# A change to a kernel

A Trainium2 kernel in raw Bass. Each change is traced through the code before it is run; then its result is given, and at the end why.

## The inputs

From the reference program:

~~~python
kernel_name = 'mk_seq_postln_d1_jaxref_r4_c45933'
_drawn_inputs = setup_inputs
def setup_inputs(seed: int=0):
    np.random.seed(seed)
    _w = jnp.asarray
    def _L0_attn_setup():
        import jax, jax.numpy as jnp
        import numpy as np
        K_FACTOR = 0.5
        key = jax.random.key(seed)
        k1, k2, k3, k4 = jax.random.split(key, 4)
        B, S, H, I = (1, 512, 1024, 2752)
        x = jax.random.normal(k1, (B, S, H), dtype=jnp.float32)
        w_gate = jax.random.normal(k2, (I, H), dtype=jnp.float32) * 0.02
        w_up = jax.random.normal(k3, (I, H), dtype=jnp.float32) * 0.02
        w_down = jax.random.normal(k4, (H, I), dtype=jnp.float32) * 0.02
        return {'x': x, 'w_gate': w_gate, 'w_up': w_up, 'w_down': w_down}
    _L0_attn_in = _L0_attn_setup()
    def _L0_ffn_setup():
        import jax, jax.numpy as jnp
        import numpy as np
        LORA_SCALING = 1.0 / 2.0
        def _qlora_linear(x, wq, A, B):
            w = jnp.tile(wq, (1, 4))
            base = x @ w.T
            lora = x @ A.T @ B.T
            return base + lora * LORA_SCALING
        key = jax.random.key(seed)
        ks = jax.random.split(key, 10)
        d, h, r = (1024, 2752, 2)
        return {'x': jax.random.normal(ks[0], (16, 1, d), dtype=jnp.float32), 'w1q': jax.random.normal(ks[1], (h, d // 4), dtype=jnp.float32) * 0.02, 'a1': jax.random.normal(ks[2], (r, d), dtype=jnp.float32) * 0.02, 'b1': jax.random.normal(ks[3], (h, r), dtype=jnp.float32) * 0.02, 'w3q': jax.random.normal(ks[4], (h, d // 4), dtype=jnp.float32) * 0.02, 'a3': jax.random.normal(ks[5], (r, d), dtype=jnp.float32) * 0.02, 'b3': jax.random.normal(ks[6], (h, r), dtype=jnp.float32) * 0.02, 'w2q': jax.random.normal(ks[7], (d, h // 4), dtype=jnp.float32) * 0.02, 'a2': jax.random.normal(ks[8], (r, h), dtype=jnp.float32) * 0.02, 'b2': jax.random.normal(ks[9], (d, r), dtype=jnp.float32) * 0.02}
    _L0_ffn_in = _L0_ffn_setup()
    _d = {'L0_attn_x': _L0_attn_in['x'], 'L0_attn_w_gate': _L0_attn_in['w_gate'], 'L0_attn_w_up': _L0_attn_in['w_up'], 'L0_attn_w_down': _L0_attn_in['w_down'], 'L0_ffn_w1q': _L0_ffn_in['w1q'], 'L0_ffn_a1': _L0_ffn_in['a1'], 'L0_ffn_b1': _L0_ffn_in['b1'], 'L0_ffn_w3q': _L0_ffn_in['w3q'], 'L0_ffn_a3': _L0_ffn_in['a3'], 'L0_ffn_b3': _L0_ffn_in['b3'], 'L0_ffn_w2q': _L0_ffn_in['w2q'], 'L0_ffn_a2': _L0_ffn_in['a2'], 'L0_ffn_b2': _L0_ffn_in['b2']}
    _x0 = _d['L0_attn_x']
    _d['L0_attn_x'] = jax.random.normal(jax.random.fold_in(jax.random.key(seed), 1), (2, 1024, 1024), dtype=_x0.dtype)
    del _x0
    return _d
def setup_inputs(seed=0):
    import zlib
    import numpy as np
    out = dict(_drawn_inputs(seed))
    spreads = {}
    factors = {'L0_ffn_a1': 8.0,
     'L0_ffn_b1': 8.0,
     'L0_ffn_a3': 8.0,
     'L0_ffn_b3': 8.0,
     'L0_ffn_a2': 8.0,
     'L0_ffn_b2': 8.0}
    for name, (base, spread) in spreads.items():
        noise = np.random.default_rng([zlib.crc32(name.encode()), seed]).standard_normal(out[name].shape)
        drawn = base * np.exp(spread * noise) if base else spread * noise
        out[name] = jnp.asarray(drawn.astype(out[name].dtype))
    for name, factor in factors.items():
        out[name] = (out[name] * factor).astype(out[name].dtype)
    return out
~~~

## The kernel

This version passes the check below. Parts that the changes do not touch are left out, as marked.

~~~python
from contextlib import ExitStack
import concourse.bass as bass
from concourse import mybir
F32 = mybir.dt.float32
F32R = mybir.dt.float32r
I8 = mybir.dt.int8
I16 = mybir.dt.int16
I32 = mybir.dt.int32
ALU = mybir.AluOpType
ACT = mybir.ActivationFunctionType
AX = mybir.AxisListType
RMAX = bass.bass_isa.ReduceOp.max
P = 128
TOK, H, I = 2048, 1024, 2752
TB = 512
NB = TOK // TB
NT = TB // P
KH = H // P
CW = 344
# ... lines 20 to 26 left out
EPS = 1e-5
# ... lines 28 to 32 left out
IQ = I // Q4
CQ = -(-IQ // P)
# ... lines 35 to 37 left out
R = 2
LORA = 0.5
STEPS = (CQ - 1) * Q4 + Q4 // 2
IB = (CQ - 1) * Q4 * P + Q4 // 2 * PAIR
LR = 96
# ... lines 43 to 48 left out
def steps_of(c):
    return Q4 if c < CQ - 1 else Q4 // 2
def place(m):
    c = m // Q4
    return c, m - Q4 * c, rows_of(c)
class Steps:
# ... lines 55 to 60 left out
    def done(self):
        self.eng.wait_ge(self.sem, self.base + self.n)
    def done_apart(self, passed):
        self.done()
        self.eng.sem_inc(passed, 1)
# ... lines 66 to 72 left out
def program(nc, xT, xtok, wg, wu, wd, w13, w2, a13, a2, b1, b3, b2, out):
    x1 = nc.dram_tensor("x1", (NB, P, NT, H), F32, kind="Internal").ap()
    with ExitStack() as ctx:
# ... lines 76 to 131 left out
        mv = sb("mv", [P, NT, 2], F32, 4)
        ve = sb("ve", [P, NT], F32, 4)
        mhalf = sb("mhalf", [P, NT], F32, 4)
        rstd = sb("rstd", [P, NT], F32, 4)
        nbias = sb("nbias", [P, NT], F32, 4)
# ... lines 137 to 144 left out
        w2h = put("w2h", [P, CQ, H], F32R)
        b13 = put("b13", [P, IB], F32R)
        b2s = put("b2s", [P, H], F32R)
        a2s = put("a2s", [P, STEPS, 2 * R], F32R)
        a2raw = put("a2raw", [P, STEPS, R], F32)
        a13s = put("a13s", [P, KH, 2 * R], F32)
        keep = put("keep", [P, 2], F32)
        t2s = put("t2s", [P, TB], F32R)
        assert over["at"] <= at["hTh"]
        over["at"] = at["xTh"]
        w2l = put("w2l", [P, CQ, H], F32R)
        w2_in_place = sb("w2_in_place", [P, CQ, H], F32, 4, offset=at["w2l"])
# ... lines 157 to 171 left out
        h2h = put("h2h", [P, 2, TB], F32R)
        h2l = put("h2l", [P, 2, TB], F32R)
# ... lines 174 to 184 left out
        hqh = put("hqh", [P, CQ, TB], F32R)
        hql = put("hql", [P, CQ, TB], F32R)
        assert over["at"] <= at["junkd"]
        banks = [bank(f"bank{i}") for i in range(8)]
# ... lines 189 to 193 left out
        hi_done, lo_done, pe_used = sem("hi_done"), sem("lo_done"), sem("pe_used")
# ... lines 195 to 201 left out
        x_in, ve_ready, rstd_ready, nb_ready, norm_done, x1_out = (
            sem("x_in"), sem("ve_ready"), sem("rstd_ready"), sem("nb_ready"), sem("norm_done"), sem("x1_out"))
# ... lines 204 to 207 left out
        x1t_done, x1t_ready, t1_done, l_ready = sem("x1t_done"), sem("x1t_ready"), sem("t1_done"), sem("l_ready")
        gg_done, uu_done, s_done, h_done, f_done = (
            sem("gg_done"), sem("uu_done"), sem("s_done"), sem("h_done"), sem("f_done"))
        hh_done, hl_done, t2_done, t2_ready = sem("hh_done"), sem("hl_done"), sem("t2_done"), sem("t2_ready")
        qh_done, ql_done, e_done, e_evac, y_in, out_done = (
            sem("qh_done"), sem("ql_done"), sem("e_done"), sem("e_evac"), sem("y_in"), sem("out_done"))
        passed_dve, passed_pool, passed_pe, passed_sp = (
            sem("passed_dve"), sem("passed_pool"), sem("passed_pe"), sem("passed_sp"))
# ... lines 216 to 221 stand in the diff
        def landed(base, i):
            return 4 * base + 16 * (i // 4) + 16
        def free_g(i, b, first):
            return (used_base(b, first) + i - 4 + 1) if (i >= 4 or not first) else None
        def free_d(i, base):
            return base + i - 4 + 1
        def free_u(i, base, first):
            if first or i >= 4:
# ... lines 230 to 232 left out
        def _(sp):
            def load(slot, dst, src, free):
                if free is not None:
                    sp.wait_ge(pe_used, free)
                sp.sem_inc(passed_sp, 1)
                sp.dma_start(dst, src).then_inc(raw_in[slot], 16)
            def load_gu_piece(w, chunk, i, free):
                c, s = i % 4 * 2 * CW, slice(i % 4 * 2 * CW, (i % 4 + 1) * 2 * CW)
                load(i % 4, w_in_place[:, s],
                     w[bass.ds(chunk, 1), :, c:c + 2 * CW].rearrange("o p n -> (o p) n"), free)
            def load_head(b, base, first):
                for i in range(4):
                    for k in (2 * i, 2 * i + 1):
                        if not first:
                            sp.wait_ge(pe_used, base - 4 + i + 1)
                        sp.sem_inc(passed_sp, 1)
# ... lines 249 to 261 left out
            def load_d(base, meanwhile=None):
                def piece(c, d, free, rows=P):
                    s = slice(d % 4 * 512, (d % 4 + 1) * 512)
# ... lines 265 to 267 left out
                if meanwhile is not None:
# ... lines 269 to 276 left out
            def x_tiles(b1, used):
                sp.wait_ge(pe_used, used)
                sp.sem_inc(passed_sp, 1)
                sp.dma_start(y[:, :, :], xtok[bass.ds(b1, 1), :, :, :].rearrange("o p t h -> (o p) t h"))\
# ... lines 281 to 300 left out
            def load_b():
                sp.wait_ge(b_zero, 1)
                for g in range(3):
                    for i, (src, c0) in enumerate(((b1, 0), (b3, 0), (b2, IB), (b2, IB))):
                        r0 = 32 * g + R * (i % 2)
                        sp.dma_start(braw[r0:r0 + R, c0:c0 + src.shape[1]], src).then_inc(b_in, 16)
            def load_xa(b, tiles=range(NT)):
                sp.wait_ge(x1_out, 16 * NT * (b + 1))
                for t in tiles:
                    if t >= 2 or not (isinstance(b, int) and b == 0):
                        sp.wait_ge(x1t_done, NT * b + t - 1)
                    sp.sem_inc(passed_sp, 1)
                    sp.dma_start(xa[:, t % 2, :], x1[bass.ds(b, 1), :, t, :].rearrange("o p h -> (o p) h"))\
                        .then_inc(xa_in[t % 2], 16)
            def load_13(b, chunks):
                base = USED2 + NW13 * b
                for c in chunks:
                    first = isinstance(b, int) and b == 0
                    for i in range(4):
                        w, k = i // 2, i % 2
                        s, m = (c % 2) * 4 + i, steps_of(c) * rows_of(c)
                        if first and c < 2:
                            if c == i == 0:
                                sp.wait_ge(b_ready, 4)
                                sp.wait_ge(pe_used, down_done_with("w13h", "hTh"))
                        else:
                            sp.wait_ge(pe_used, base + 4 * (c - 1))
                        sp.sem_inc(passed_sp, 1)
                        sp.wait_ge(hi_done, base + 4 * (c - 1) + i + 1)
                        sp.sem_inc(passed_sp, 1)
                        sp.dma_start(w13_in_place[:, s, 0:m], w13[c, w, k, :, 0:m])\
                            .then_inc(raw_in[i], 16)
            def load_y(b):
                sp.wait_ge(x1_out, 16 * NT * NB)
                if isinstance(b, int) and b == 0:
                    pass
                else:
                    sp.wait_ge(out_done, 16 * NT * b)
                sp.sem_inc(passed_sp, 1)
# ... lines 340 to 345 left out
            load_13(0, range(2, CQ))
            load_y(0)
            with sp.Fori(1, NB) as b:
                load_13(b, (0,))
                load_xa(b)
                load_13(b, range(1, CQ))
                load_y(b)
            sp.wait_ge(out_done, 16 * NT * NB)
        @block.gpsimd
        def _(pool):
# ... lines 356 to 361 left out
            nc.gpsimd.memset(mhalf[:], -0.5).then_inc(pool_s, 1)
# ... lines 363 to 368 left out
            def low_gu_piece(n, i):
                s = slice((i % 4) * 2 * CW, (i % 4 + 1) * 2 * CW)
# ... lines 371 to 383 left out
            def low_d(base):
                def one(n, d, rows):
                    s = slice((d % 4) * 512, (d % 4 + 1) * 512)
                    low(n, wh[0:rows, s], wl[0:rows, s], w_in_place[0:rows, s])
                for d in range(4):
                    one(base + d, d, rows_in(NC - 1 - d // 2))
                with pool.Fori(1, ND // 4) as g:
                    for d in range(4):
                        one(base + 4 * g + d, d, P)
            def flagged(b):
# ... lines 394 to 402 stand in the diff
                low_gu_piece(NG + i, i)
            for j in range(NJ):
                for t in range(NT):
                    if j < NJ - 2:
                        low_gu_piece(NG + 4 * (j + 2) + t, t)
                    w = w0[:, j, t, :]
                    pool.wait_ge(u0_copied, 4 * j + t + 1)
                    nc.gpsimd.tensor_tensor(w, w, s0[:, j, t, :], ALU.mult).then_inc(w0_ready, 1)
            flagged(0)
            with pool.Fori(1, NB) as b:
# ... lines 413 to 420 left out
                inv_std(b - 1)
                low_gu(base_u, 4)
            for d in range(ND):
                sl = slice((d % 4) * 512, (d % 4 + 1) * 512)
                rows = rows_in(NC - 1 - d // 2)
                low(LAST_D + d, wh[0:rows, sl], wl[0:rows, sl], w_in_place[0:rows, sl])
                if d == 4:
# ... lines 428 to 430 left out
                    nc.gpsimd.affine_select(out=keep[:, 0:1], in_=keep[:, 0:1], compare_op=ALU.is_ge, fill=0.0,
                                            base=R - 1, pattern=[[0, 1]], channel_multiplier=-1).then_inc(keep_ready, 1)
                    nc.gpsimd.affine_select(out=keep[:, 1:2], in_=keep[:, 1:2], compare_op=ALU.is_ge, fill=0.0,
                                            base=-R, pattern=[[0, 1]], channel_multiplier=1).then_inc(keep_ready, 1)
                    nc.gpsimd.memset(t2s[0:LR, :].bitcast(F32), 0.0).then_inc(keep_ready, 1)
                if d == 19:
                    pool.wait_ge(pe_used, down_done_with("braw", "hTl"))
                    nc.gpsimd.memset(braw[0:LR, :], 0.0).then_inc(b_zero, 1)
                if d == 28:
                    pool.wait_ge(pe_used, max(down_done_with("lg", "hTh"), down_done_with("lu", "hTl")))
                    nc.gpsimd.memset(lg[0:LR, :].bitcast(F32), 0.0).then_inc(keep_ready, 1)
                    nc.gpsimd.memset(lu[0:LR, :].bitcast(F32), 0.0).then_inc(keep_ready, 1)
                if d >= ND - NW2:
                    e = d - (ND - NW2)
                    c, sl, rows = e // 2, slice((e % 2) * 512, (e % 2 + 1) * 512), rows_of(e // 2)
                    pool.wait_ge(w2_hi, e + 1)
                    less(w2h[0:rows, c, sl], w2l[0:rows, c, sl], w2_in_place[0:rows, c, sl], w2_lo)
            def low_13(b, c, i):
                s, m = (c % 2) * 4 + i, steps_of(c) * rows_of(c)
                low(USED2 + NW13 * b + 4 * c + i, w13h[:, s, 0:m], w13l[:, s, 0:m], w13_in_place[:, s, 0:m])
            def steps_2(b, last):
                def low_h(m):
                    rows = place(m)[2]
                    pool.wait_ge(hh_done, STEPS * b + m + 1)
                    nc.gpsimd.tensor_tensor(h2l[0:rows, m % 2, :], h2[0:rows, m % 2, :],
                                            h2h[0:rows, m % 2, :].bitcast(F32), ALU.subtract).then_inc(hl_done, 1)
                def low_q(c):
                    rows = rows_of(c)
                    pool.wait_ge(qh_done, CQ * b + c + 1)
                    nc.gpsimd.tensor_tensor(hql[0:rows, c, :], fold[0:rows, :], hqh[0:rows, c, :].bitcast(F32),
                                            ALU.subtract).then_inc(ql_done, 1)
                for m in range(STEPS):
                    c, q, _ = place(m)
                    if c < CQ - 1:
# ... lines 465 to 468 left out
                    if m:
                        low_h(m - 1)
                    if q == 0 and c:
                        low_q(c - 1)
                    if m == 5:
                        inv_std(NB + b - 1)
                low_h(STEPS - 1)
                low_q(CQ - 1)
            for i in range(4):
                low_13(0, 0, i)
            steps_2(0, False)
# ... lines 480 to 486 stand in the diff
            def high(count, slot, hi, piece):
                act.wait_ge(raw_in[slot], count)
                nc.scalar.copy(hi, piece).then_inc(hi_done, 1)
            def high_gu_piece(count, i):
                s = slice((i % 4) * 2 * CW, (i % 4 + 1) * 2 * CW)
                high(count, i % 4, wh[:, s], w_in_place[:, s])
            def high_d(base, d):
                rows = rows_in(NC - 1 - d // 2)
                s = slice((d % 4) * 512, (d % 4 + 1) * 512)
# ... lines 496 to 501 left out
            def evac(b, j, p, base):
                for t in range(NT):
                    if t < NT - 1:
                        act.wait_ge(g_done, 3 * NJ * b + 3 * j + t + 1)
                    else:
                        act.wait_ge(pe_used, base + 4 * j + 4)
                    if isinstance(b, int) and b == 0:
                        dst = s0[:, bass.ds(j, 1), t, :].rearrange("p o n -> p (o n)")
                    else:
                        dst = v[:, t, bass.ds(j * CW, CW)]
                    nc.scalar.activation(dst, banks[4 * p + t][:, 0:CW], ACT.Silu)\
# ... lines 513 to 530 left out
            def search(b, piece, fourth=True):
                for r in range(ROUNDS):
# ... lines 533 to 542 left out
                    act.sem_inc(signs, 1)
                    if fourth:
                        piece()
            def turned(b, j, p):
                for m, c in enumerate(SETS[j]):
                    act.wait_ge(t_done, NC * b + c + 1)
                    if c == YC and not (isinstance(b, int) and b == 0):
                        act.wait_ge(x1_out, 16 * NT * b)
                    rows = rows_in(c)
                    nc.scalar.copy(hTh[0:rows, c, :], banks[4 * p + m][0:rows, :]).then_inc(t_hi, 1)
# ... lines 553 to 566 left out
            def norm(b1, n, dst, sent):
                act.wait_ge(nb_ready, n + 1)
                for t in range(NT):
                    norm_tile(t)
                for t in range(NT):
                    send_tile(n, t, b1, dst, sent)
            def norm_tile(t):
                nc.scalar.activation(y[:, t, :], y[:, t, :], ACT.Identity, scale=rstd[:, t:t + 1],
                                     bias=nbias[:, t:t + 1]).then_inc(norm_done, 1)
            def send_tile(n, t, b1, dst, sent):
                act.wait_ge(norm_done, NT * n + t + 1)
                act.dma_start(dst[bass.ds(b1, 1), :, t, :].rearrange("o p h -> (o p) h"), y[:, t, :])\
                    .then_inc(sent, 16)
# ... lines 580 to 585 left out
            def copy_u(j, t):
                if t < NT - 1:
                    act.wait_ge(u_done, 3 * j + t + 1)
                else:
                    act.wait_ge(pe_used, NG + 4 * j + 4)
                nc.scalar.copy(w0[:, j, t, :], banks[4 * (j % 2) + t][:, 0:CW]).then_inc(u0_copied, 1)
# ... lines 592 to 625 left out
            for d in range(3, ND):
                high_d(last_d, d)
                if d == 29:
                    act.wait_ge(b_in, 16 * 12)
                    nc.scalar.mul(b13[0:LR, :], braw[0:LR, 0:IB], LORA).then_inc(b_ready, 1)
                    nc.scalar.mul(b2s[0:LR, :], braw[0:LR, IB:IB + H], LORA).then_inc(b_ready, 1)
                if d >= ND - NW2 - 2 and d < ND - 2:
# ... lines 633 to 635 left out
                    c, sl, rows = e // 2, slice((e % 2) * 512, (e % 2 + 1) * 512), rows_of(e // 2)
                    act.wait_ge(w2_raw[e], 16)
                    nc.scalar.copy(w2h[0:rows, c, sl], w2_in_place[0:rows, c, sl]).then_inc(w2_hi, 1)
            def high_13(b, c, i):
                s, m = (c % 2) * 4 + i, steps_of(c) * rows_of(c)
                high(4 * (USED2 + NW13 * b) + 16 * (c + 1), i, w13h[:, s, 0:m], w13_in_place[:, s, 0:m])
            def turned_x(b, t):
                act.wait_ge(x1t_done, NT * b + t + 1)
                if not (isinstance(b, int) and b == 0 and t == 0):
                    act.wait_ge(t1_done, NT * b + t)
                    act.wait_ge(l_fold, NT * b + t)
                for i in range(2):
                    nc.scalar.copy(x1T[:, 4 * i:4 * i + 4, :].rearrange("p k t -> p (k t)"), banks[5 + i][:, :])\
                        .then_inc(x1t_ready, 1)
            def steps_2(b, last, before):
                def high_h(m):
                    rows = place(m)[2]
                    act.wait_ge(h_done, STEPS * b + m + 1)
                    if m >= 2:
                        act.wait_ge(t2_done, STEPS * b + m - 1)
                    nc.scalar.copy(h2h[0:rows, m % 2, :], h2[0:rows, m % 2, :]).then_inc(hh_done, 1)
                def high_q(c):
                    rows = rows_of(c)
                    act.wait_ge(f_done, CQ * b + c + 1)
                    nc.scalar.copy(hqh[0:rows, c, :], fold[0:rows, :]).then_inc(qh_done, 1)
                for m in range(STEPS):
                    c, q, rows = place(m)
                    if c < CQ - 1:
# ... lines 664 to 667 left out
                    act.wait_ge(gg_done, STEPS * b + m + 1)
                    if m >= 2:
                        act.wait_ge(h_done, STEPS * b + m - 1)
                    nc.scalar.activation(sg[0:rows, m % 2, :], banks[2 * (m % 2)][0:rows, :], ACT.Silu).then_inc(s_done, 1)
# ... lines 672 to 676 left out
                    if m == 8:
                        act.wait_ge(nb_ready, NB + b)
                    if 0 <= t < NT and m % 2 == 0:
                        norm_tile(t)
                    elif 0 <= t < NT:
                        send_tile(NB + b - 1, t, *before)
                high_h(STEPS - 1)
                high_q(CQ - 1)
            for i in range(4):
                high_13(0, 0, i)
            for t in range(NT):
                turned_x(0, t)
            steps_2(0, False, (NB - 1, x1, x1_out))
            for t in range(NT):
                turned_x(1, t)
            with act.Fori(1, NB - 1) as b:
                steps_2(b, False, (b - 1, out, out_done))
# ... lines 694 to 700 stand in the diff
            es = Steps(dve, exact_s)
            EXACT = 2 + 31 * (5 + NT) + NT + 1 + NT * (1 + 7 * NJ)
            V = nc.vector
            dve.sem_inc(g_freed, 8)
            dve.sem_inc(u_freed, 8)
            dve.wait_ge(consts, 2)
            def step(ins):
                st.mark(ins)
            def take_gate_0():
                with dve.Fori(0, NJ) as j:
                    st.loop(j, NT)
                    for t in range(NT):
                        dve.wait_ge(g_freed, 8 + 4 * j + t + 1)
                        s = s0[:, bass.ds(j, 1), t, :].rearrange("p o n -> p (o n)")
                        step(V.scalar_tensor_tensor(out=v[:, t, bass.ds(j * CW, CW)], in0=s, scalar=-1.0, in1=s,
                                                    op0=ALU.mult, op1=ALU.max, accum_out=mags[:, t, bass.ds(j, 1)]))
                    st.end(NT, NJ)
            def take_gate(b):
                with dve.Fori(0, NJ // 2) as jj:
                    st.loop(jj, 16)
                    for q in range(2):
                        for t in range(NT):
                            dve.wait_ge(g_freed, 8 + 4 * NJ * b + 8 * jj + 4 * q + t + 1)
                            s = v[:, t, bass.ds((2 * jj + q) * CW, CW)]
                            step(V.tensor_scalar(sgn[:, t, bass.ds((2 * jj + q) * CW, CW)], s, 0.0, 2.0,
                                                 ALU.is_ge, ALU.mult))
                            st.done()
                            step(V.scalar_tensor_tensor(out=s, in0=s, scalar=-1.0, in1=s, op0=ALU.mult, op1=ALU.max,
                                                        accum_out=mags[:, t, bass.ds(2 * jj + q, 1)]))
                    st.end(16, NJ // 2)
            def say_probe():
                st.done()
                V.tensor_scalar(negt[:], tc[:, 0, :], -1.0, None, ALU.mult).then_inc(probe, 1)
            def count(b, r):
                say_probe()
                for t in (0, 1):
                    step(V.tensor_scalar(junkd[:, :], v[:, t, :], tc[:, 0, t:t + 1], None, ALU.is_lt, ALU.add,
# ... lines 738 to 740 left out
                step(V.tensor_tensor(sadd[:], ssum[:, :, 0], ssum[:, :, 1], ALU.add))
                st.done()
                step(V.tensor_scalar(sadd[:], sadd[:], -0.5, I / 2 - 0.25, ALU.mult, ALU.add))
                st.done()
                step(V.tensor_scalar(tc[:, 1, 2:4], sadd[:], 12582912.0, -12582912.0, ALU.add, ALU.add))
                st.done()
            def search(b):
                st.done()
                step(V.tensor_reduce(le[:, 0, :], mags[:], AX.X, ALU.add))
                st.done()
                step(V.tensor_scalar(tc[:, 0, :], le[:, 0, :], 0.75 / I, None, ALU.mult))
                step(V.memset(lc[:], 0.0))
                step(V.tensor_scalar(hc[:, 0, :], le[:, 0, :], 2.001 / I, None, ALU.mult))
                step(V.memset(hc[:, 1, :], float(I)))
                for r in range(ROUNDS):
# ... lines 756 to 758 left out
                    step(V.scalar_tensor_tensor(out=qa[:], in0=le[:], scalar=BIG, in1=tc[:], op0=ALU.mult, op1=ALU.max))
                    step(V.scalar_tensor_tensor(out=qb[:], in0=le[:], scalar=BIG, in1=tc[:], op0=ALU.mult, op1=ALU.min))
# ... lines 761 to 767 left out
                    step(V.tensor_scalar(qb[:, 0, :], lc[:, 1, :], -1.0, KEEP_FROM + 4.0, ALU.mult, ALU.add))
# ... lines 769 to 777 left out
                for t in range(NT):
# ... lines 779 to 790 left out
                    step(V.tensor_scalar(junkd[:, :], v[:, t, :], tc[:, 0, t:t + 1], None, ALU.is_lt, ALU.add,
# ... lines 792 to 797 left out
                dve.sem_inc(passed_dve, 1)
# ... lines 799 to 801 left out
                with dve.Else():
                    dve.sem_inc(exact_s, EXACT)
            def exact():
# ... lines 805 to 807 left out
                with dve.Fori(0, 31) as i:
# ... lines 809 to 812 left out
                    for t in range(NT):
                        es.mark(V.tensor_scalar(junkd[:, :], v[:, t, :], le[:, 0, t:t + 1], None, ALU.is_lt, ALU.add,
# ... lines 815 to 818 left out
                    es.mark(V.tensor_tensor(taken[:], taken[:], bit[:], ALU.mult))
# ... lines 820 to 824 left out
                for t in range(NT):
                    es.mark(V.tensor_scalar(junkd[:, :], v[:, t, :], tc[:, 0, t:t + 1], None, ALU.is_lt, ALU.add,
                                            accum_out=tc[:, 1, t:t + 1]))
                    es.done()
                es.mark(V.tensor_scalar(qa[:, 0, :], tc[:, 1, :], -1.0, float(KEEP_FROM), ALU.mult, ALU.add))
                eq, nth = scr[:, 0:CW], scr[:, CW:2 * CW]
                for t in range(NT):
                    es.mark(V.memset(carry[:], 0.0))
                    with dve.Fori(0, NJ) as j:
# ... lines 834 to 838 left out
                        es.mark(V.tensor_tensor_scan(nth, eq, eq, carry[:, 0:1], ALU.add, ALU.max))
                        es.done()
                        es.mark(V.tensor_copy(carry[:], nth[:, CW - 1:CW]))
                        es.mark(V.scalar_tensor_tensor(out=eq, in0=nth, scalar=qa[:, 0, t:t + 1], in1=eq, op0=ALU.is_le,
                                                       op1=ALU.mult))
                        es.done()
                        es.mark(V.tensor_scalar(eq, eq, -1.0, 1.0, ALU.mult, ALU.add))
                        es.done()
                        es.mark(V.tensor_tensor(s, s, eq, ALU.mult))
                        es.done()
                        es.mark(V.scalar_tensor_tensor(out=s, in0=eq, scalar=-1.0, in1=s, op0=ALU.add, op1=ALU.add))
# ... lines 850 to 852 left out
            def take_down(b1, used):
                dve.wait_ge(x_in, 16 * (b1 + 1))
                for n in range(2):
                    for t in range(NT):
                        if t < NT - 1:
                            dve.wait_ge(d_done, 6 * b1 + 3 * n + t + 1)
                        else:
                            dve.wait_ge(pe_used, used + ND - 1 + n)
# ... lines 861 to 878 stand in the diff
                    s, g = v[:, t, j * CW:(j + 1) * CW], sgn[:, t, j * CW:(j + 1) * CW]
                    st.done()
                    step(V.scalar_tensor_tensor(out=s, in0=s, scalar=tc[:, 0, t:t + 1], in1=s, op0=ALU.is_ge,
                                                op1=ALU.mult))
                    st.done()
                    step(V.scalar_tensor_tensor(out=s, in0=g, scalar=-1.0, in1=s, op0=ALU.add, op1=ALU.mult))
            def take_up(b, used, bias=None):
                masked(b, 0)
                for j in range(NJ):
                    for t in range(NT):
# ... lines 889 to 892 left out
                        else:
                            dve.wait_ge(pe_used, used + 4 * j + 4)
                        V.tensor_tensor(s, banks[4 * (j % 2) + t][:, 0:CW], s, ALU.mult).then_inc(u_freed, 1)
                    if j < NJ - 1:
                        masked(b, j + 1)
                    if j == 1 and bias is not None:
                        norm_bias(bias)
                    turned(b, j)
            def turned(b, j):
                for m, c in enumerate(SETS[j]):
                    rows = rows_in(c)
                    dve.wait_ge(t_hi, NC * b + c + 1)
                    V.tensor_tensor(hTl[0:rows, c, :], banks[4 * (j % 2) + m][0:rows, :],
                                    hTh[0:rows, c, :].bitcast(F32), ALU.subtract).then_inc(t_lo, 1)
            def take_w0():
                for j in range(NJ):
                    for t in range(NT):
                        s = v[:, t, j * CW:(j + 1) * CW]
                        dve.wait_ge(w0_ready, 4 * j + t + 1)
                        V.scalar_tensor_tensor(out=s, in0=s, scalar=tc[:, 0, t:t + 1], in1=w0[:, j, t, :],
                                               op0=ALU.is_ge, op1=ALU.mult).then_inc(u_freed, 1)
# ... lines 914 to 922 left out
            with dve.Fori(1, NB) as b:
# ... lines 924 to 930 left out
                norm_sums(b - 1)
# ... lines 932 to 934 left out
            step(V.tensor_copy(a2s[:, :, 0:R], a2raw[:, :, :]))
            st.done()
            V.tensor_tensor(a2s[:, :, R:2 * R], a2raw[:, :, :], a2s[:, :, 0:R].bitcast(F32), ALU.subtract)\
                .then_inc(a_ready, 1)
            dve.wait_ge(b_ready, 2)
            V.scalar_tensor_tensor(out=b13[64:LR, :], in0=braw[64:LR, 0:IB], scalar=LORA,
                                   in1=b13[64:LR, :].bitcast(F32), op0=ALU.mult, op1=ALU.subtract).then_inc(b_ready, 1)
            V.scalar_tensor_tensor(out=b2s[64:LR, :], in0=braw[64:LR, IB:IB + H], scalar=LORA,
                                   in1=b2s[64:LR, :].bitcast(F32), op0=ALU.mult, op1=ALU.subtract).then_inc(b_ready, 1)
            take_down(NB - 1, LAST_D)
            def fold_x(b, t):
                dve.wait_ge(x1t_ready, 2 * (NT * b + t + 1))
                if t == 0 and not (isinstance(b, int) and b == 0):
                    dve.wait_ge(uu_done, STEPS * b)
# ... lines 949 to 952 left out
                tt = slice(t * P, (t + 1) * P)
                step(V.tensor_copy(xsh[:, :, tt], xf[:]))
                st.done()
                step(V.tensor_tensor(xsl[:, :, tt], xf[:], xsh[:, :, tt].bitcast(F32), ALU.subtract))
            def low_rank_x(b):
                dve.wait_ge(t1_done, NT * (b + 1))
                n = 2 * R
                step(V.tensor_copy(th[0:n, :], banks[7][0:n, :]))
                st.done()
                step(V.tensor_tensor(tl[0:n, :], banks[7][0:n, :], th[0:n, :].bitcast(F32), ALU.subtract))
                st.done()
                for i, dst in enumerate((lg, lu)):
                    for p0, src in ((0, th), (32, tl), (64, th)):
                        step(V.tensor_scalar(dst[p0:p0 + n, :], src[0:n, :].bitcast(F32), keep[0:n, i:i + 1], None,
                                             ALU.mult))
                st.done()
                dve.sem_inc(l_ready, 1)
            def steps_2(b):
                for m in range(STEPS):
                    c, q, rows = place(m)
                    dve.wait_ge(uu_done, STEPS * b + m + 1)
                    dve.wait_ge(s_done, STEPS * b + m + 1)
                    if m >= 2:
                        dve.wait_ge(hl_done, STEPS * b + m - 1)
                    st.done()
                    V.tensor_tensor(h2[0:rows, m % 2, :], banks[2 * (m % 2) + 1][0:rows, :], sg[0:rows, m % 2, :],
                                    ALU.mult).then_inc(h_done, 1)
                    dve.wait_ge(h_done, STEPS * b + m + 1)
                    last = q == steps_of(c) - 1
                    ins = None
                    if q == 1:
                        if c:
                            dve.wait_ge(ql_done, CQ * b + c)
                        ins = V.tensor_tensor(fold[0:rows, :], h2[0:rows, 0, :], h2[0:rows, 1, :], ALU.add)
                    elif q > 1:
                        st.done()
                        ins = V.tensor_tensor(fold[0:rows, :], fold[0:rows, :], h2[0:rows, m % 2, :], ALU.add)
                    if last:
                        ins.then_inc(f_done, 1)
                        dve.wait_ge(f_done, CQ * b + c + 1)
                    elif ins is not None:
                        step(ins)
                    if 1 <= m <= NT:
                        norm_sums(NB + b - 1, [m - 1])
                    if m == 7:
                        norm_bias(NB + b - 1)
            def low_rank_h(b):
                n = 2 * R
                dve.wait_ge(t2_done, STEPS * (b + 1))
                step(V.tensor_copy(t2s[0:n, :], banks[4][0:n, :]))
                step(V.tensor_copy(t2s[64:64 + n, :], banks[4][0:n, :]))
                st.done()
                V.tensor_tensor(t2s[32:32 + n, :], banks[4][0:n, :], t2s[0:n, :].bitcast(F32), ALU.subtract)\
                    .then_inc(t2_ready, 1)
            def take_out(b, t):
                if t == 0:
                    dve.wait_ge(y_in, 16 * (b + 1))
                for n in range(2):
                    dve.wait_ge(e_done, 2 * NT * b + 2 * t + n + 1)
                    s = y[:, t, n * 512:(n + 1) * 512]
                    V.tensor_tensor(s, banks[2 * (t % 2) + n][:, :], s, ALU.add).then_inc(e_evac, 1)
            dve.wait_ge(keep_ready, 5)
            for t in range(NT):
                fold_x(0, t)
            low_rank_x(0)
            def block_2(b):
                steps_2(b)
# ... lines 1020 to 1028 stand in the diff
            with dve.Fori(1, NB - 1) as b:
                st.loop(b - 1, per)
                block_2(b)
                st.end(per, NB - 2)
            steps_2(NB - 1)
# ... lines 1034 to 1042 stand in the diff
            def three(dst, ah, al, bh, bl, start, stop):
                nc.tensor.matmul(dst, ah, bh, start=start, stop=False)
                nc.tensor.matmul(dst, ah, bl, start=False, stop=False)
                return nc.tensor.matmul(dst, al, bh, start=False, stop=stop)
            def chunk(b, base, jj, q, done, first_waits, inside=None, takes_x=False):
                for i in range(4):
                    pe.wait_ge(lo_done, base + 8 * jj + 4 * q + i + 1)
                    if takes_x:
                        pe.wait_ge(x_lo, KH * b + 2 * i + 2)
                    for k in (2 * i, 2 * i + 1):
                        w = slice(k * CW, (k + 1) * CW)
                        for t in range(NT):
                            if k == 0:
                                first_waits(t)
                            tt = slice(t * P, (t + 1) * P)
                            ins = three(banks[4 * q + t][:, 0:CW], xTh[:, k, tt], xTl[:, k, tt], wh[:, w],
# ... lines 1059 to 1061 left out
                    ins.then_inc(pe_used, 1)
                    if i == 2 and inside is not None:
                        inside()
            def turn(b, j, p):
                pe.wait_ge(u_freed, 8 + 4 * NJ * b + 4 * (j + 1))
                pe.sem_inc(passed_pe, 1)
                for m, c in enumerate(SETS[j]):
                    rows = rows_in(c)
                    for t in range(NT):
                        ins = nc.tensor.transpose(banks[4 * p + m][0:rows, t * P:(t + 1) * P],
                                                  v[:, t, c * P:c * P + rows], ident[:, :])
                    ins.then_inc(t_done, 1)
            def turned(b, j):
                pe.wait_ge(t_lo, NC * b + SETS[j][-1] + 1)
                pe.sem_inc(passed_pe, 1)
# ... lines 1077 to 1098 left out
            def down(b1, base, bank_waits):
                for d in range(ND):
# ... lines 1101 to 1103 left out
                    w = slice((d % 4) * 512, (d % 4 + 1) * 512)
                    for t in range(NT):
                        if d < 2 and t >= 2 or d == t == 0:
                            bank_waits(2 * t + n)
                        tt = slice(t * P, (t + 1) * P)
                        ins = three(banks[2 * t + n][:, :], hTh[0:rows, c, tt], hTl[0:rows, c, tt],
# ... lines 1110 to 1112 left out
                    ins.then_inc(pe_used, 1)
            def silu_taken(b, n):
                pe.wait_ge(g_freed, 4 * NJ * (b + 1) + n)
                pe.sem_inc(passed_pe, 1)
# ... lines 1117 to 1128 left out
            with pe.Fori(1, NB) as b:
# ... lines 1130 to 1132 left out
                def y_taken(j, t):
                    bank = 4 * j + t
                    pe.wait_ge(d_evac, 8 * (b - 1) + 4 * (bank % 2) + bank // 2 + 1)
                    pe.sem_inc(passed_pe, 1)
# ... lines 1137 to 1139 left out
            down(NB - 1, used_base(NB, False), lambda bank: None)
            def turn_x(b, t):
                pe.wait_ge(xa_in[t % 2], 16 * (2 * b + t // 2 + 1))
                if not (isinstance(b, int) and b == 0 and t == 0):
                    pe.wait_ge(x1t_ready, 2 * (NT * b + t))
                for k in range(KH):
                    ins = nc.tensor.transpose(banks[5 + k // 4][:, (k % 4) * P:(k % 4 + 1) * P],
                                              xa[:, t % 2, k * P:(k + 1) * P], ident[:, :])
# ... lines 1148 to 1176 stand in the diff
                        if m >= 2:
                            pe.wait_ge((s_done, h_done)[i], STEPS * b + m - 1)
                            pe.sem_inc(passed_pe, 1)
                        for k in range(KQ):
                            s, mm = (c % 2) * 4 + 2 * i + k, slice(q * rows, (q + 1) * rows)
                            three(dst, w13h[:, s, mm], w13l[:, s, mm], xsh[:, k, :], xsl[:, k, :], k == 0, False)
# ... lines 1183 to 1209 stand in the diff
                turn_x(0, t)
                low_rank(0, t)
            pe.wait_ge(b_ready, 4)
            pe.wait_ge(a_ready, 1)
            pe.wait_ge(keep_ready, 5)
            pe.wait_ge(w2_lo, NW2)
            def block_2(b):
# ... lines 1217 to 1224 stand in the diff
            steps_2(NB - 1)
            for t in range(NT):
                down_2(NB - 1, t)
def kernel(L0_attn_x, L0_attn_w_gate, L0_attn_w_up, L0_attn_w_down, L0_ffn_w1q, L0_ffn_a1, L0_ffn_b1, L0_ffn_w3q,
           L0_ffn_a3, L0_ffn_b3, L0_ffn_w2q, L0_ffn_a2, L0_ffn_b2):
    import numpy as np
    import concourse.bacc as bacc
    from concourse.bass_utils import run_bass_kernel_spmd as run
# ... lines 1233 to 1240 left out
    def by_step(a):
        rest = a.shape[1:]
        a = a.reshape(Q4, IQ, *rest)
        out = np.zeros((CQ, Q4, P, *rest), a.dtype)
        out[:CQ - 1] = a[:, :(CQ - 1) * P].reshape(Q4, CQ - 1, P, *rest).swapaxes(0, 1)
        flat = out[CQ - 1].reshape(Q4 * P, *rest)
        for q in range(Q4):
            at = q // 2 * PAIR + q % 2 * HALF
            flat[at:at + LASTQ] = a[q, (CQ - 1) * P:]
        return out.reshape(CQ, Q4 * P, *rest)
    w13 = np.stack([by_step(np.asarray(w).reshape(I, KQ, P)) for w in (L0_ffn_w1q, L0_ffn_w3q)])
    w13 = np.ascontiguousarray(w13.transpose(1, 0, 3, 4, 2))
    def low_b(b):
        return np.ascontiguousarray(by_step(np.asarray(b)).reshape(CQ * Q4 * P, R)[:IB].T)
    a2 = by_step(turned(L0_ffn_a2))
    a2p = np.zeros((P, STEPS, R), a2.dtype)
    for m in range(STEPS):
        c, q, rows = place(m)
        a2p[:rows, m] = a2[c, q * rows:(q + 1) * rows]
    w2 = np.zeros((CQ, P, H), a2.dtype)
    w2t = turned(L0_ffn_w2q)
    w2[:CQ - 1] = w2t[:(CQ - 1) * P].reshape(CQ - 1, P, H)
    for at in (0, HALF):
        w2[CQ - 1, at:at + LASTQ] = w2t[(CQ - 1) * P:]
    a13 = np.concatenate([np.asarray(L0_ffn_a1), np.asarray(L0_ffn_a3)]).reshape(2 * R, KH, P)
# ... lines 1266 to 1275 left out
~~~

## The check

Each version is built for the chip and then run in the instruction-level simulator with its race detector on. The run must end, and the outputs must be finite and agree with the reference within bounds. A version can fail by a data race, a semaphore race, a deadlock, NaN or inf, wrong values, a read of memory that it has not written, or a refusal by the build. The simulator fills memory that was never written with NaN and refuses most reads of bytes that still belong to an earlier tile.

## Change 1, to the kernel above

~~~diff
--- before.py
+++ after.py
@@ -216,6 +216,7 @@
         exact_s = sem("exact_s")
         consts, dve_s, act_s, pool_s = sem("consts"), sem("dve_s"), sem("act_s"), sem("pool_s")
         block = ctx.enter_context(nc.Block())
+        FRONT, BACK = slice(0, NT - 1), slice(NT - 1, NT)
         LAST_D = USED2 - ND
         def used_base(b, first):
             return 0 if first else USED0 + USEDB * (b - 1)
@@ -394,9 +395,9 @@
                 pool.wait_ge(bad_ready, b + 1)
                 pool.sem_inc(passed_pool, 1)
                 nc.gpsimd.partition_all_reduce(flag[:, 0:1], bad[:, 0:1], P, RMAX).then_inc(flag_ready, 1)
-            def inv_std(b1):
-                pool.wait_ge(ve_ready, b1 + 1)
-                nc.gpsimd.tensor_tensor(rstd[:], ve[:], mhalf[:], ALU.pow).then_inc(rstd_ready, 1)
+            def inv_std(n, whole=slice(0, NT)):
+                pool.wait_ge(ve_ready, n + 1)
+                nc.gpsimd.tensor_tensor(rstd[:, whole], ve[:, whole], mhalf[:, whole], ALU.pow).then_inc(rstd_ready, 1)
             low_head(0, 0)
             low_gu(0, 4)
             for i in range(8):
@@ -480,7 +481,8 @@
             with pool.Fori(1, NB - 1) as b:
                 steps_2(b, False)
             steps_2(NB - 1, True)
-            inv_std(2 * NB - 1)
+            inv_std(2 * NB - 1, FRONT)
+            inv_std(2 * NB, BACK)
         @block.scalar
         def _(act):
             st = Steps(act, act_s)
@@ -694,7 +696,11 @@
                 for t in range(NT):
                     turned_x(b + 1, t)
             steps_2(NB - 1, True, (NB - 2, out, out_done))
-            norm(NB - 1, 2 * NB - 1, out, out_done)
+            for n, tiles in ((2 * NB - 1, range(NT - 1)), (2 * NB, (NT - 1,))):
+                act.wait_ge(nb_ready, n + 1)
+                for t in tiles:
+                    norm_tile(t)
+                    send_tile(2 * NB - 1, t, NB - 1, out, out_done)
         @block.vector
         def _(dve):
             st = Steps(dve, dve_s)
@@ -861,18 +867,18 @@
                         s = y[:, t, n * 512:(n + 1) * 512]
                         V.tensor_tensor(s, banks[2 * t + n][:, :], s, ALU.add).then_inc(d_evac, 1)
                 dve.wait_ge(d_evac, 8 * (b1 + 1))
-            def norm_sums(n, tiles=range(NT)):
+            def norm_sums(n, tiles=range(NT), whole=slice(0, NT)):
                 for t in tiles:
                     for i in range(2):
                         step(V.bn_stats(stats[:, t, i, :], y[:, t, i * 512:(i + 1) * 512]))
                     st.done_apart(passed_dve)
                     step(V.bn_aggr(mv[:, t, :], stats[:, t, :, :].rearrange("p n s -> p (n s)")))
-                if tiles[-1] == NT - 1:
-                    st.done()
-                    V.tensor_scalar(ve[:], mv[:, :, 1], EPS, None, ALU.add).then_inc(ve_ready, 1)
-            def norm_bias(n):
+                if tiles[-1] == whole.stop - 1:
+                    st.done()
+                    V.tensor_scalar(ve[:, whole], mv[:, whole, 1], EPS, None, ALU.add).then_inc(ve_ready, 1)
+            def norm_bias(n, whole=slice(0, NT)):
                 dve.wait_ge(rstd_ready, n + 1)
-                V.scalar_tensor_tensor(out=nbias[:], in0=mv[:, :, 0], scalar=-1.0, in1=rstd[:], op0=ALU.mult,
+                V.scalar_tensor_tensor(out=nbias[:, whole], in0=mv[:, whole, 0], scalar=-1.0, in1=rstd[:, whole], op0=ALU.mult,
                                        op1=ALU.mult).then_inc(nb_ready, 1)
             def masked(b, j):
                 for t in range(NT):
@@ -1020,9 +1026,10 @@
                 low_rank_h(b)
                 for t in range(NT):
                     fold_x(b + 1, t)
+                    if t == NT - 1:
+                        low_rank_x(b + 1)
                     take_out(b, t)
                 dve.wait_ge(e_evac, 2 * NT * (b + 1))
-                low_rank_x(b + 1)
             n0 = st.n
             block_2(0)
             per = st.n - n0
@@ -1034,9 +1041,11 @@
             low_rank_h(NB - 1)
             for t in range(NT):
                 take_out(NB - 1, t)
-            dve.wait_ge(e_evac, 2 * NT * NB)
-            norm_sums(2 * NB - 1)
-            norm_bias(2 * NB - 1)
+                dve.wait_ge(e_evac, 2 * NT * (NB - 1) + 2 * (t + 1))
+                norm_sums(2 * NB - 1 + t // (NT - 1), [t], FRONT if t < NT - 1 else BACK)
+                if t == NT - 2:
+                    norm_bias(2 * NB - 1, FRONT)
+            norm_bias(2 * NB, BACK)
         @block.tensor
         def _(pe):
             pe.wait_ge(consts, 2)
@@ -1148,29 +1157,31 @@
                 ins.then_inc(x1t_done, 1)
             def low_rank(b, t):
                 pe.wait_ge(x1t_ready, 2 * (NT * b + t + 1))
-                if t == 0:
-                    pe.sem_inc(passed_pe, 1)
+                pe.sem_inc(passed_pe, 1)
                 for k in range(KH):
                     ins = nc.tensor.matmul(banks[7][0:2 * R, t * P:(t + 1) * P], a13s[:, k, :], x1T[:, k, :],
                                            start=k == 0, stop=k == KH - 1)
                 ins.then_inc(t1_done, 1)
+            def low_h(b, m, frees):
+                c, q, rows = place(m)
+                pe.wait_ge(hl_done, STEPS * b + m + 1)
+                pe.sem_inc(passed_pe, 1)
+                w = a2s[0:rows, m, :]
+                i1 = nc.tensor.matmul(banks[4][0:2 * R, :], w, h2h[0:rows, m % 2, :], start=m == 0, stop=False)
+                if frees:
+                    i1.then_inc(pe_used, 4)
+                nc.tensor.matmul(banks[4][0:2 * R, :], w, h2l[0:rows, m % 2, :], start=False,
+                                 stop=m == STEPS - 1).then_inc(t2_done, 1)
             def steps_2(b):
                 base = USED2 + NW13 * b
                 pe.wait_ge(l_ready, b + 1)
-                def low_h(m, frees):
-                    c, q, rows = place(m)
-                    pe.wait_ge(hl_done, STEPS * b + m + 1)
-                    pe.sem_inc(passed_pe, 1)
-                    w = a2s[0:rows, m, :]
-                    i1 = nc.tensor.matmul(banks[4][0:2 * R, :], w, h2h[0:rows, m % 2, :], start=m == 0, stop=False)
-                    if frees:
-                        i1.then_inc(pe_used, 4)
-                    nc.tensor.matmul(banks[4][0:2 * R, :], w, h2l[0:rows, m % 2, :], start=False,
-                                     stop=m == STEPS - 1).then_inc(t2_done, 1)
                 for m in range(STEPS):
                     c, q, rows = place(m)
                     if q == 0:
                         pe.wait_ge(lo_done, base + 4 * c + 4)
+                        pe.sem_inc(passed_pe, 1)
+                    if m < 2 and not (isinstance(b, int) and b == 0):
+                        pe.wait_ge(e_evac, 2 * NT * b - 2 + 2 * m)
                         pe.sem_inc(passed_pe, 1)
                     for i, (low_x, done) in enumerate(((lg, gg_done), (lu, uu_done))):
                         dst = banks[2 * (m % 2) + i][0:rows, :]
@@ -1183,27 +1194,34 @@
                         mm = slice(c * Q4 * P + q * rows, c * Q4 * P + (q + 1) * rows)
                         nc.tensor.matmul(dst, b13[0:LR, mm], low_x[0:LR, :], start=False, stop=True).then_inc(done, 1)
                     if m >= 2:
-                        low_h(m - 2, q == steps_of(c) - 1)
-                low_h(STEPS - 2, False)
-                low_h(STEPS - 1, False)
-            def down_2(b, t):
+                        low_h(b, m - 2, q == steps_of(c) - 1)
+                low_h(b, STEPS - 2, False)
+            def down_2(b, t, between=None):
                 if t == 0:
-                    pe.wait_ge(ql_done, CQ * (b + 1))
+                    pe.wait_ge(ql_done, CQ * b + CQ - 1)
                     pe.sem_inc(passed_pe, 1)
                 elif t >= 2:
                     pe.wait_ge(e_evac, 2 * NT * b + 2 * (t - 1))
                     pe.sem_inc(passed_pe, 1)
                 tt = slice(t * P, (t + 1) * P)
                 for n in range(2):
-                    dst, w = banks[2 * (t % 2) + n][:, :], slice(n * 512, (n + 1) * 512)
+                    w = slice(n * 512, (n + 1) * 512)
                     for c in range(CQ):
                         rows = rows_of(c)
-                        three(dst, hqh[0:rows, c, tt], hql[0:rows, c, tt], w2h[0:rows, c, w], w2l[0:rows, c, w],
-                              c == 0, False)
-                    if t == 0 and n == 0:
-                        pe.wait_ge(t2_ready, b + 1)
-                        pe.sem_inc(passed_pe, 1)
-                    nc.tensor.matmul(dst, t2s[0:LR, tt], b2s[0:LR, w], start=False, stop=True).then_inc(e_done, 1)
+                        if t == n == 0 and c == CQ - 1:
+                            low_h(b, STEPS - 1, False)
+                            pe.wait_ge(ql_done, CQ * (b + 1))
+                            pe.sem_inc(passed_pe, 1)
+                        three(banks[2 * (t % 2) + n][:, :], hqh[0:rows, c, tt], hql[0:rows, c, tt], w2h[0:rows, c, w],
+                              w2l[0:rows, c, w], c == 0, False)
+                    if n == 0 and between is not None:
+                        between()
+                if t == 0:
+                    pe.wait_ge(t2_ready, b + 1)
+                    pe.sem_inc(passed_pe, 1)
+                for n in range(2):
+                    nc.tensor.matmul(banks[2 * (t % 2) + n][:, :], t2s[0:LR, tt], b2s[0:LR, n * 512:(n + 1) * 512],
+                                     start=False, stop=True).then_inc(e_done, 1)
             pe.wait_ge(small_in, 16 * 2)
             pe.wait_ge(d_evac, 8 * NB)
             for t in range(NT):
@@ -1217,8 +1235,7 @@
                 steps_2(b)
                 for t in range(NT):
                     turn_x(b + 1, t)
-                    down_2(b, t)
-                    low_rank(b + 1, t)
+                    down_2(b, t, lambda: low_rank(b + 1, t))
             block_2(0)
             with pe.Fori(1, NB - 1) as b:
                 block_2(b)
~~~

### Trace

1. Hunks in order.
- `FRONT, BACK`: slices 0:3 and 3:4 (NT = 4).
- Pool `inv_std(n, whole)`: column slices of `rstd`, `ve`, `mhalf`. The tail call becomes two, n = 7 and n = 8.
- ACT tail: `norm` becomes an interleaved norm/send, tiles 0..2 after `nb_ready` 8 and tile 3 after 9.
- DVE `norm_sums`/`norm_bias`: take `whole`.
- DVE `block_2`: `low_rank_x(b + 1)` moves ahead of `take_out(b, 3)`.
- DVE tail: statistics per tile.
- PE `low_rank`: one more `passed_pe` increment per tile.
- PE `steps_2`: `low_h` is hoisted out, the last `low_h` is removed, and `e_evac` waits are added at m = 0, 1.
- PE `down_2`: starts on `ql_done` CQ*b + CQ - 1, contains `low_h(STEPS - 1)`, calls `between` after n = 0, and closes both banks with the `b2s` matmuls at the end.
- PE `block_2`: `low_rank` becomes the `between` call.

2. Constants: I = 2752 and Q4 = 4 (a2 folds by four), so IQ = 688, CQ = 6, STEPS = 5*4 + 2 = 22. Even m uses banks 0,1 and odd m uses banks 2,3. `down_2` t even writes banks 0,1 and t odd writes 2,3. Bank 4 holds the low-rank h, banks 5,6 the transposes, bank 7 the low-rank x.

3. Does `down_2(b, 0)` overwrite bank 0 before step m = 20 is read out? The earlier wait for the sixth `ql_done` covered everything; the new one, 6b+5, counts only through chunk 4 (m = 16..19) and does not cover the DVE read of bank 1 at m = 20. But `low_h(b, STEPS - 2, False)` still runs first on PE and waits `hl_done` 22b+21. That comes from Pool after `hh_done`, from ACT after `h_done` 22b+21, from DVE after it had waited `s_done` 22b+21. So both the Silu read of bank 0 and the DVE read of bank 1 are complete. Meanwhile m = 21 is read from banks 2,3, which are different banks. The first write there is `down_2(b, 1)`, after `low_h(b, 21)` waited `hl_done` 22b+22. Ordered.

4. Are `hqh` and `hql` ready? Chunks 0..4 need `ql_done` 6b+5. Pool's `low_q(c)` waits `qh_done`, so the ACT half follows transitively. Chunk 5 is read only after `pe.wait_ge(ql_done, CQ * (b + 1))`, in n = 0; every later use follows in PE order. Concurrent writes to index 5 touch other bytes than indices 0..4.

5. Can the delayed `low_h(21)` close a cycle?
- ACT `high_h(21)` waits `t2_done` 22b+20, reached by `low_h(19)` at m = 21 on PE.
- DVE's fold at m = 21 (q = 1) waits `ql_done` 6b+5. Pool does `low_q(4)` at m = 20, before `low_h(20)`.
- Pool ends with `low_h(21)`, `low_q(5)`; neither needs the PE beyond what has been issued.
- PE `turn_x(b+1, 0)` stands before it and waits `x1t_ready` 8(b+1), from the previous round, and `xa_in`, loaded by SP after `load_13(b+1, (0,))`. With NW13 = 24 that load needs `pe_used` up to chunk 4, freed at m = 19.

The chain advances.

6. `low_h(21)` inserts bank 4 matmuls between matmuls of bank 0's open group. The Trainium skill's PSUM page says the first matmul's clear covers only its own 2 KiB bank; here `start` is false except at m = 0, and the banks differ. Likewise two open groups in banks 2(t%2) and 2(t%2)+1, with bank 7's `low_rank` between them, do not disturb one another.

7. `t2_ready` is now awaited after both n loops at t = 0. DVE `low_rank_h(b)` waits `t2_done` 22(b+1), reached by `low_h(21)` inside the same `down_2`. The `between` call comes first: `low_rank(b+1, 0)` waits `x1t_ready` 2(4(b+1)+1), which ACT's `turned_x(b+1, 0)` gives after `high_q(5)`, itself dependent on work already issued. DVE is not needed there, since `l_fold` 4(b+1) was met in the earlier round. Then DVE does `fold_x(b+1,0)` and `take_out(b,0)`, whose `e_done` 8b+1 follows the two `b2s` matmuls.

8. Middle and last trips. At t = 2 PE waits `e_evac` 8b+2, given by `take_out(b,0)`. At t = 3 it waits 8b+4, given by `take_out(b,1)`. DVE at t = 3: `fold_x(b+1,3)` needs ACT `turned_x(b+1,3)`, which needs `t1_done` 4(b+1)+3 from t = 2's `between` and `l_fold` from `fold_x(b+1,2)`. Then `low_rank_x(b+1)` waits `t1_done` 4(b+2), given by `between` in `down_2(b,3)`, before its second half and independent of `take_out(b,3)`. No cycle.

9. What does the early `low_rank_x` unprotect? It writes `lg`, `lu`, which `steps_2(b)` read; DVE has already waited `uu_done` 22(b+1). Its `l_ready` follows `st.done()`, so `xsh`/`xsl` from the folds are covered. But `l_ready` no longer implies that banks 2,3 were read by `take_out(b,3)`, so `steps_2(b+1)` could overwrite them.

The new lines decide: for block b' = b+1, m = 0 waits `e_evac` 8b'-2, meaning t = 0..2 evacuated, so banks 0,1 are free. m = 1 waits 8b', so banks 2,3 are free. Block 0 needs neither. The trip to `steps_2(NB - 1)` uses 22 and 24. Exact.

10. Other buffers crossing blocks. `t2s` and bank 4: DVE rewrites `t2s` after the earlier `e_done`, and PE restarts bank 4 after `t2_ready`. `h2h` slots 0,1 are rewritten after `h_done` of the next block, which follows DVE's wait on `t2_done` 22(b+1). `hqh` is rewritten after the next block's folds, later than `e_done` 8(b+1). Bank 7: `steps_2(b)` waited `l_ready` b+1, so `low_rank_x(b)` has read it. DVE marks per block are unchanged in number, since only their order moves, so `st.end(per, NB - 2)` holds.

11. DVE tail, NB = 4. t = 0: `take_out`, `e_evac` 26, statistics, no `ve`, as 0 ≠ 2. t = 1: 28, none. t = 2: 30, 2 == FRONT.stop-1, so `st.done()` covers all three `bn_aggr` and `ve_ready` becomes 8. Pool n = 7 waits 8 and gives `rstd_ready` 8; DVE `norm_bias(7, FRONT)` waits 8 and gives `nb_ready` 8. t = 3: n = 7 + 3//3 = 8, BACK triggers, `ve_ready` 9, then `norm_bias(8, BACK)` waits 9. Pool has already finished `steps_2`, and `down_2(3,3)` needs only `e_evac` 28, so DVE's pause is harmless. Default calls keep the trigger at tile 3.

12. ACT tail: `send_tile(7, t, ...)` waits `norm_done` 28+t+1, with 7 earlier norms of 4 tiles, so 29..32 match for t = 0..3. While tiles 0..2 are normalised and sent, DVE writes only `y[:,3,:]` and columns 3 of `ve`, `nbias`; Pool writes `rstd[:,3]`. Are the old readers of `rstd[:,3]` finished? `take_out` waited `y_in`, and SP had waited `out_done` 16*4*3 before that load, hence the earlier norm tiles were done. SP's final `out_done` total still gets 16 per tile.

13. Operands: `ve[:, 3:4]`, `mv[:, 3:4, 0]` and the rest are [P,1], fp32, SBUF, all starting at partition 0, so the Vector page's quadrant hazard does not arise. Pool touches no PSUM. `low_h` on PE is defined before `steps_2` and `down_2`; its `rows` is local, and the lambda runs at once with its current t. The hidden lines inside `fold_x` and `Steps` are not altered.

14. No fault found. The riskiest new access is step m = 1's write of banks 2,3 after the early `l_ready`; it is closed by `pe.wait_ge(e_evac, 2 * NT * b - 2 + 2 * m)`. Next is bank 0 in `down_2`, closed by `low_h(b, STEPS - 2, False)`. The forecast is that the version passes.

Verdict before the run: it passes the check (chance of passing: 90 in 100).

### Result

The version passed the check.

## Why change 1 passed

A near version failed with a data race:

~~~text
RaceCondition: Single-core race (core 0)
WRITE(rstd_89) without proper synchronization with prior op READ(rstd_89) which is Activation instruction #1207, but this WRITE is only synchronized with Activation instructions through #1206.
Prior Instruction I-4906 : ACT Activation wait:S[nb_ready]>=8 out=[dt.float32@y_64_set:[[4096, 128], [1, 1024]]] in=[dt.float32@y_64_set:[[4096, 128], [1, 1024]], dt.float32@nbias_90_set:[[4, 128], [1, 1]], dt.float32@rstd_89_set:[[4, 128], [1, 1]], 0] func=ActivationFunctionType.Identity  update:S[norm_done]++1
[cut]
~~~

From that version to this one (the hunks that bear on the fault; one other is left out):

~~~diff
--- before.py
+++ after.py
@@ -217,4 +217,5 @@
         consts, dve_s, act_s, pool_s = sem("consts"), sem("dve_s"), sem("act_s"), sem("pool_s")
         block = ctx.enter_context(nc.Block())
+        FRONT, BACK = slice(0, NT - 1), slice(NT - 1, NT)
         LAST_D = USED2 - ND
         def used_base(b, first):
@@ -395,7 +396,7 @@
                 pool.sem_inc(passed_pool, 1)
                 nc.gpsimd.partition_all_reduce(flag[:, 0:1], bad[:, 0:1], P, RMAX).then_inc(flag_ready, 1)
-            def inv_std(b1):
-                pool.wait_ge(ve_ready, b1 + 1)
-                nc.gpsimd.tensor_tensor(rstd[:], ve[:], mhalf[:], ALU.pow).then_inc(rstd_ready, 1)
+            def inv_std(n, whole=slice(0, NT)):
+                pool.wait_ge(ve_ready, n + 1)
+                nc.gpsimd.tensor_tensor(rstd[:, whole], ve[:, whole], mhalf[:, whole], ALU.pow).then_inc(rstd_ready, 1)
             low_head(0, 0)
             low_gu(0, 4)
@@ -481,6 +482,6 @@
                 steps_2(b, False)
             steps_2(NB - 1, True)
-            inv_std(2 * NB - 1)
-            inv_std(2 * NB)
+            inv_std(2 * NB - 1, FRONT)
+            inv_std(2 * NB, BACK)
         @block.scalar
         def _(act):
@@ -873,10 +874,10 @@
                     st.done_apart(passed_dve)
                     step(V.bn_aggr(mv[:, t, :], stats[:, t, :, :].rearrange("p n s -> p (n s)")))
-                if tiles[-1] in ends:
-                    st.done()
-                    V.tensor_scalar(ve[:], mv[:, :, 1], EPS, None, ALU.add).then_inc(ve_ready, 1)
-            def norm_bias(n):
+                if tiles[-1] == whole.stop - 1:
+                    st.done()
+                    V.tensor_scalar(ve[:, whole], mv[:, whole, 1], EPS, None, ALU.add).then_inc(ve_ready, 1)
+            def norm_bias(n, whole=slice(0, NT)):
                 dve.wait_ge(rstd_ready, n + 1)
-                V.scalar_tensor_tensor(out=nbias[:], in0=mv[:, :, 0], scalar=-1.0, in1=rstd[:], op0=ALU.mult,
+                V.scalar_tensor_tensor(out=nbias[:, whole], in0=mv[:, whole, 0], scalar=-1.0, in1=rstd[:, whole], op0=ALU.mult,
                                        op1=ALU.mult).then_inc(nb_ready, 1)
             def masked(b, j):
@@ -1042,8 +1043,8 @@
                 take_out(NB - 1, t)
                 dve.wait_ge(e_evac, 2 * NT * (NB - 1) + 2 * (t + 1))
-                norm_sums(2 * NB - 1 + t // (NT - 1), [t], [NT - 2, NT - 1])
+                norm_sums(2 * NB - 1 + t // (NT - 1), [t], FRONT if t < NT - 1 else BACK)
                 if t == NT - 2:
-                    norm_bias(2 * NB - 1)
-            norm_bias(2 * NB)
+                    norm_bias(2 * NB - 1, FRONT)
+            norm_bias(2 * NB, BACK)
         @block.tensor
         def _(pe):
~~~

The easiest place to break is the tail's second round of `rstd`. ACT starts tile 0 at `nb_ready` 8, reading `rstd[:, 0:1]`, while DVE goes on to tile 3 and Pool then runs a second `inv_std`. Nothing makes Pool wait for those ACT reads: it waits only on `ve_ready`, which DVE raises without waiting for the final norm.

The near version wrote all of `rstd[:]` in both calls. Its message names the read, an Activation waiting `S[nb_ready]>=8`, and a write ordered only through #1206, not #1207. The writer's record is cut, so `inv_std(2 * NB)` is the likely writer. By the code it would have stored the same values in columns 0..2, but an unordered write is a race to the checker whatever it stores (rule from the message).

Here `rstd[:, whole]` with `inv_std(2 * NB, BACK)` writes column 3 alone, and tiles 0..2 read columns 0..2. `nbias[:, whole]` separates the bias likewise. Column 3's earlier reader, the previous block's last norm, is covered by `sp.wait_ge(out_done, 16 * NT * b)`, 192 at b = 3, then `y_in` 64 before `take_out`; the load itself is left out.

The parent kernel used whole tiles safely, since one `inv_std(2 * NB - 1)` preceded all the final reads.

On a chip. No chip run of this version is shown, and a pass in the simulator leaves that open.

The trace in hindsight. Step 12 decided it: disjoint columns, and column 3's old readers done.
- Step 1, "one more `passed_pe` increment per tile": tile 0 already had one; only tiles 1..3 gain one.
- Step 2, "a2 folds by four": the folded weight is `w2q`, of shape (d, h // 4); `a2` keeps all h columns. The constants stand.
- Step 7, "`e_done` 8b+1 follows the two `b2s` matmuls": the first posts 8b+1, the second 8b+2.
- Step 12, "DVE writes only `y[:,3,:]` and columns 3 of `ve`, `nbias`": it also writes `stats[:, 3, ...]` and `mv[:, 3, :]`, which ACT does not read.
- Step 13, "and the rest are [P,1]": the FRONT slices are [P,3].

Step 14 ranked PSUM banks above `rstd`. Step 12 relied on the left-out load in `load_y`, step 5 on the unprinted NW13. The pass settles the bank and deadlock doubts for the simulator only.

To carry over. When a final normalisation is split so that one part starts early, check that each later write of the shared statistics touches only the columns whose readers are already ordered before it.
